# A change to a kernel

A Trainium2 kernel in raw Bass. Each change is traced through the code before it is run; then its result is given, and at the end why.

## The inputs

From the reference program:

~~~python
kernel_name = 'mk_cond_seq_d2_seqx_r4_c9cc2d'
~~~

The reference program's inputs, by name, type and shape:

~~~text
x: float32 [128, 64, 256]
itok_B_0_7: int32 [128]
itok_B_0_15: int32 [128]
L0_cond_Wi: float32 [8, 256, 1024]
L0_cond_bi: float32 [8, 1024]
L0_cond_Wo: float32 [8, 1024, 256]
L0_cond_bo: float32 [8, 256]
L0_cond_gamma: float32 [8, 256]
L0_cond_beta: float32 [8, 256]
L1_cond_down_W: float32 [64, 256]
L1_cond_down_b: float32 [64]
L1_cond_up_W: float32 [256, 64]
L1_cond_up_b: float32 [256]
L1_cond_expert_W: float32 [16, 64, 64]
L1_cond_expert_b: float32 [16, 64]
L1_cond_domain_emb: float32 [16, 64]
L1_cond_ln_gamma: float32 [256]
L1_cond_ln_beta: float32 [256]
~~~

## The kernel

This version passes the check below. Parts that the changes do not touch are left out, as marked.

~~~python
import concourse.bass as bass
from concourse import mybir
from contextlib import ExitStack
B, S, D = 128, 64, 256
E0, I = 8, 1024
E1, A = 16, 64
P = 128
KD, KI = D // P, I // P
TILES = B // 2 + E0 // 2
SLOTS = 2 * TILES
ENTRIES = E1 + 2
WCH, NCH = 512, 8
CHUNKS = E0 * NCH
QC = WCH // 2
FIRST_CHUNKS = NCH
SLOTS_W = 4
XS, HS, WS = 8.0, 8.0, 512.0
AS, CS = 8.0, 512.0
EPS0, EPS1 = 1e-12, 1e-5
LEAD = NCH
STEPS = TILES + 5
GROUP, PARTS = 32, 3
IDX_SP = 0
IDX_PE = IDX_SP + 6 * STEPS
IDX_EXP = IDX_PE + 4 * STEPS + 3
IDX_CHUNK = IDX_EXP + TILES + 2
IDX_LEN = IDX_CHUNK + E0
def build(nc, t):
    fp32, f16, i32 = mybir.dt.float32, mybir.dt.float16, mybir.dt.int32
    ALU, ACT, AX = mybir.AluOpType, mybir.ActivationFunctionType, mybir.AxisListType
    ctx = ExitStack()
    with ctx:
        def sb(name, shape, dt=fp32):
            return ctx.enter_context(nc.sbuf_tensor(name, shape, dt))
        def pb(name, shape):
            return ctx.enter_context(nc.psum_tensor(name, shape, fp32))
        def sem(name):
            return ctx.enter_context(nc.semaphore(name))
        W = [sb(f"W{c}", [P, E0, 2, 2, QC], f16) for c in range(NCH)]
        w_flat = [w[:, :, :, :, :].rearrange("p e u r q -> p (e u r q)") for w in W]
        PLACE = 2 * WCH
# ... lines 42 to 44 left out
        gb_c = sb("gb_c", [P, E0 * 2 * KD])
        lng = sb("lng", [P, D])
        lnb = sb("lnb", [P, D])
        upT = sb("upT", [P, D])
        downT = sb("downT", [P, KD, 2, A])
# ... lines 50 to 65 left out
        st1 = sb("st1", [P, 9])
        mv = sb("mv", [P, 2, 2])
        rs = sb("rs", [P, 2])
        z1 = sb("z1", [P, D])
        gb_tile = sb("gb_tile", [P, 2 * KD])
        yT = sb("yT", [P, KD, P])
        sel_tile = sb("sel_tile", [P, 4, P], f16)
        yg = sb("yg", [P, 2, D])
        a1 = sb("a1", [P, P])
        a1s = sb("a1s", [P, 2, P], f16)
# ... lines 76 to 79 left out
        def home(c, place):
            return W[c][:, place, :, :, :].rearrange("p u r q -> p (u r q)").bitcast(fp32)
        first_stage = [home(m, E0 - 2) for m in range(FIRST_CHUNKS)]
        taken = [0] * NCH
        def early(c, *shape):
            n = shape[0] if len(shape) == 1 else shape[0] * shape[1]
            a = home(c, E0 - 1)[:, taken[c]:taken[c] + n]
            taken[c] += n
            return a if len(shape) == 1 else a.rearrange("p (a b) -> p a b", b=shape[1])
        ew = [early(0, E1 // 2, A), early(1, E1 // 2, A)]
        wt = [early(2, 8, A), yg[:, :, :].rearrange("p a (b c) -> p (a b) c", c=A)]
        embb = early(3, 4, GROUP)
        oh_all = early(3, 4, GROUP)
# ... lines 93 to 99 left out
        before = early(6, SLOTS)
# ... lines 101 to 140 left out
        g_in = sem("g_in")
        ln_in = sem("ln_in")
        first_in = [sem(f"first_in{n}") for n in range(FIRST_CHUNKS)]
        w_in = [sem(f"w_in{n}") for n in range(SLOTS_W)]
# ... lines 145 to 147 left out
        CHUNK_READY, FIRST_READY, SRC_READY, TILE_READY, ALL_READY = 1, 2, 3, 4, 5
        iota_ready = sem("iota_ready")
        const_ready = sem("const_ready")
        ident_ready = sem("ident_ready")
        sort_step = sem("sort_step")
        pool_step = sem("pool_step")
        onehot_ready = sem("onehot_ready")
        counted = sem("counted")
        slots_ready = sem("slots_ready")
        src_row = sem("src_row")
        tile_rows = sem("tile_rows")
        dst_rows = sem("dst_rows")
        sel_rows = sem("sel_rows")
        cols_ready = sem("cols_ready")
        idx_ready = sem("idx_ready")
        turned = sem("turned")
        wt_ready = sem("wt_ready")
        embb_ready = sem("embb_ready")
        u_summed = sem("u_summed")
        u_ready = sem("u_ready")
        b_summed = sem("b_summed")
        b_ready = sem("b_ready")
        bo_ready = sem("bo_ready")
        parts_ready = sem("parts_ready")
        sel_ready = sem("sel_ready")
        c_round = sem("c_round")
        c_copied = sem("c_copied")
        c_hi = sem("c_hi")
        c_plain_hi = sem("c_plain_hi")
        c_plain = sem("c_plain")
        w_first_hi = sem("w_first_hi")
        w_first = sem("w_first")
        w_hi = sem("w_hi")
        w_lo = sem("w_lo")
        xhi_done = sem("xhi_done")
        x_split = sem("x_split")
        bi_done = sem("bi_done")
        s1_half = sem("s1_half")
        gelu_half = sem("gelu_half")
        hhi_half = sem("hhi_half")
        hlo_half = sem("hlo_half")
        s2_done = sem("s2_done")
        r1_done = sem("r1_done")
        st1_done = sem("st1_done")
        mv1_done = sem("mv1_done")
        rs_done = sem("rs_done")
        z1_done = sem("z1_done")
        tr_done = sem("tr_done")
        gb_done = sem("gb_done")
        yT_done = sem("yT_done")
        yg_done = sem("yg_done")
        down_done = sem("down_done")
        a1_done = sem("a1_done")
        a1_hi = sem("a1_hi")
        a1_lo = sem("a1_lo")
        sel_done = sem("sel_done")
        up_done = sem("up_done")
        r2_done = sem("r2_done")
        st2_done = sem("st2_done")
        mv2_done = sem("mv2_done")
        z2_done = sem("z2_done")
        zg_done = sem("zg_done")
        y_done = sem("y_done")
        block = ctx.enter_context(nc.Block())
        def need(eng, s, value):
            if isinstance(value, int) and value <= 0:
                return
            eng.wait_ge(s, value)
        def index(eng, at, top):
            return nc.values_load(idx[0:1, bass.ds(at, 1)], engines=[eng.engine], min_val=0, max_val=top,
                                  skip_runtime_bounds_check_because="the sorting clips every index")
        def indices(eng, at, count, top):
            return nc.values_load_multi_w_load_instructions(
                idx[0:1, bass.ds(at, count)], engines=[eng.engine], min_val=0, max_val=top,
                skip_runtime_bounds_check_because="the sorting clips every index")[1]
        HALF = [slice(0, A), slice(A, 2 * A)]
        def own(parts_n):
            return a1_own[P - parts_n:P, :].rearrange("p (b s) -> p b s", s=S)[:, 0:4:3, :]
        def exists(i):
            return not isinstance(i, int) or 0 <= i < TILES
        def run(eng, step, unroll=4, ahead=0):
            lead, mid = LEAD - ahead, CHUNKS - FIRST_CHUNKS - ahead
            for i in range(lead):
                j = i + ahead
                step(i, i % 2, i % 4, (j % NCH, (j + FIRST_CHUNKS) // NCH, j % SLOTS_W))
            tail = mid + (TILES - 2 - mid) // 4 * 4
            for begin, end, weights, times in ((lead, mid, True, unroll), (mid, tail, False, 4)):
                with eng.Fori(0, (end - begin) // times) as n:
                    i = eng.snap(n * times + begin)
                    for q in range(times):
                        step(i + q, q % 2, (begin + q) % 4,
                             (q, n + (FIRST_CHUNKS + LEAD) // NCH, (LEAD + q) % SLOTS_W) if weights else False)
            for i in range(tail, STEPS):
                step(i, i % 2, i % 4, False)
        def loads(i, parity, each):
            n = 16 * each
            return ((i - parity) // 2 + 1) * n if isinstance(i, int) else (i - parity) * (n // 2) + n
        def w_loads(i, slot_n):
            if isinstance(i, int):
                return 16 * ((i - slot_n) // SLOTS_W + 1)
            return (i - slot_n) * (16 // SLOTS_W) + 16
        FIRST_ORDER = (0, 2, 1, 3, 4, 5, 6, 7)
        @block.sync
        def _(sp):
            AHEAD = 2
            for n in range(2):
                sp.dma_start(tok_i[:, n:n + 1], t[f"itok{n}"].rearrange("(p a) -> p a", a=1)).then_inc(tok_in[n], 16)
            for n in range(2):
                sp.dma_start(ew[n][HALF[0], :, :], t["expert_W"][:, n * E1 // 2:(n + 1) * E1 // 2, :])\
                  .then_inc(expert_in, 16)
            for n in range(2):
                sp.dma_start(upT[HALF[n], :], t["up_W"]).then_inc(up_in, 16)
            for n in range(2):
                half = HALF[n]
                for k in range(KD):
                    sp.dma_start(downT[:, k, n, :], t["down_W"][k * P:k * P + P, :]).then_inc(adapter_in, 16)
                sp.dma_start(downb[half, :], t["down_b"].rearrange("(p a) -> p a", a=1)).then_inc(adapter_in, 16)
            def inside(b):
                return [nc.s_assert_within(r, 0, B - 1, skip_runtime_bounds_check_because="the sorting clips every index")
                        for r in b]
            def load_turned(b, i, parity):
                need(sp, x_split, i - 1)
                for n in range(2):
                    sp.dma_start(x_T[:, parity, :, S * n:S * n + S],
                                 t["xT"][bass.ds(b[n] * P, P), :].rearrange("p (k s) -> p k s", k=KD))\
                      .then_inc(xT_in[parity], 16)
            def load_natural(b, i, parity):
                need(sp, r1_done, i - 1)
                for n in range(2):
                    sp.dma_start(x_nat[S * n:S * n + S, parity, :], t["x"][bass.ds(b[n] * S, S), :])\
                      .then_inc(xnat_in[parity], 16)
            def load_later(j, expert, m, slot_n):
                if not isinstance(j, int) or j >= SLOTS_W:
                    sp.wait_ge(w_lo, j - (SLOTS_W - 1))
                sp.dma_start(stage[:, slot_n, :], t["w"][bass.ds((expert + m) * P, P), :]).then_inc(w_in[slot_n], 16)
            def first_chunk(place_n):
                return index(sp, IDX_CHUNK + place_n, CHUNKS - NCH)
# ... lines 285 to 293 left out
            sp.dma_start(g_t[:, :], t["gamma"].partition_broadcast(P)).then_inc(g_in, 16)
            for dst, name in ((lng, "ln_gamma"), (lnb, "ln_beta")):
                sp.dma_start(dst[:, :], t[name].partition_broadcast(P)).then_inc(ln_in, 16)
            sp.wait_ge(idx_ready, ALL_READY)
            def step(i, parity, four, weights):
                if weights:
                    if weights[0] == 0:
                        expert[0] = first_chunk(weights[1])
                    load_later(i + AHEAD, expert[0], weights[0], weights[2])
                if exists(i + 2) or exists(i - 5):
                    b = indices(sp, 6 * i + IDX_SP, 6, SLOTS - 1)
                if exists(i + 2):
                    load_turned(inside(b[2:4]), i + 2, parity)
                if exists(i - 5):
                    sp.wait_ge(y_done, i - 4)
                    for n in range(2):
                        sp.dma_start(t["out"][bass.ds(b[4 + n] * S, S), :], y[S * n:S * n + S, 1 - parity, :])\
                          .then_inc(y_out[1 - parity], 16)
                if exists(i):
                    load_natural(inside(b[0:2]), i, parity)
            run(sp, step, NCH, AHEAD)
            for n in range(2):
                sp.wait_ge(y_out[n], 16 * TILES)
        @block.gpsimd
        def _(pool):
            pool.iota(cols[:, 0:1], [[0, 1]], base=0, channel_multiplier=1,
                      allow_small_or_imprecise_dtypes=True).then_inc(iota_ready, 1)
            pool.iota(iota_g[:, :], [[1, GROUP]], base=0, channel_multiplier=0,
                      allow_small_or_imprecise_dtypes=True).then_inc(iota_ready, 1)
            pool.memset(ones[:, :], 1.0).then_inc(iota_ready, 1)
            pool.iota(below[:, :], [[1, P]], base=0, channel_multiplier=-1,
                      allow_small_or_imprecise_dtypes=True).then_inc(iota_ready, 1)
            pool.iota(iota_r[:, :], [[1, SLOTS]], base=0, channel_multiplier=0,
                      allow_small_or_imprecise_dtypes=True).then_inc(iota_ready, 1)
            pool.memset(cols[:, 1:2], 1.0).then_inc(iota_ready, 1)
            pool.memset(oh_all[:, :, :], 0.0).then_inc(iota_ready, 1)
            pool.memset(neg_half[:, 0:2], -0.5).then_inc(const_ready, 1)
            pool.memset(st1[:, 6:8], 0.0).then_inc(const_ready, 1)
            pool.memset(st1[:, 8:9], EPS0 * D).then_inc(const_ready, 1)
            pool.memset(st2[:, 6:8], 0.0).then_inc(const_ready, 1)
            pool.memset(st2[:, 8:9], EPS1 * D).then_inc(const_ready, 1)
            pool.memset(a1s[:, :, :], 0.0).then_inc(const_ready, 1)
            n_pool = [0]
            def link(ins):
                n_pool[0] += 1
                ins.then_inc(pool_step, 1)
                pool.wait_ge(pool_step, n_pool[0])
            link(pool.memset(sel9[0:E0 + 1, :, :], 0.0))
            link(pool.affine_select(out=sel9[0:E0 + 1, 0:PARTS, :], in_=sel9[0:E0 + 1, 0:PARTS, :],
                                    compare_op=ALU.not_equal, fill=1.0, base=ENTRIES,
                                    pattern=[[0, PARTS], [-1, GROUP]], channel_multiplier=1))
            link(pool.affine_select(out=sel9[0:E0 + 1, 0:PARTS, 0:ENTRIES], in_=sel9[0:E0 + 1, 0:PARTS, 0:ENTRIES],
                                    compare_op=ALU.is_ge, fill=1.0, base=E0 - 1,
                                    pattern=[[0, PARTS], [0, ENTRIES]], channel_multiplier=-1))
            link(pool.memset(embb[HALF[0], :, :], 0.0))
            link(pool.memset(parts[:, :], 0.0))
            link(pool.memset(bo_parts[:, :], 0.0))
            pool.wait_ge(emb_in, 2 * 16)
            def thrice(a):
                return a.unsqueeze(1).to_broadcast([a.shape[0], PARTS, a.shape[1]])
            link(pool.tensor_tensor(embb[HALF[0], 0:PARTS, 0:E1], thrice(exb[HALF[0], :]), thrice(emb[HALF[0], :]),
                                    ALU.add))
            link(pool.tensor_copy(embb[HALF[0], 0:PARTS, E1:E1 + 1], thrice(emb[HALF[0], 0:1])))
            pool.tensor_copy(embb[HALF[0], 0:PARTS, E1 + 1:E1 + 2], thrice(emb[HALF[0], E1 - 1:E1]))\
                .then_inc(embb_ready, 1)
            def split_rows(whole, left, half, dst):
                for n in range(PARTS):
                    high = half[:, n * D:n * D + D]
                    link(pool.tensor_copy(high, whole if n == 0 else left))
                    at = slice(GROUP * n, GROUP * n + GROUP)
                    link(pool.tensor_copy(dst[at, :], high[at, :]))
                    if n < PARTS - 1:
                        link(pool.tensor_tensor(left, whole if n == 0 else left, high, ALU.subtract))
            pool.wait_ge(b_ready, 1)
            split_rows(b_s[:, :], b_rest, b_16, bo_parts)
            pool.sem_inc(bo_ready, 1)
            pool.wait_ge(idx_ready, TILE_READY)
            pool.wait_ge(cols_in, 2 * 16)
            def gather_bi(e, i, parity):
                need(pool, gelu_half, 2 * i - 2)
                pool.tensor_copy(bi_tile[:, parity, :], bi_c[:, bass.ds(e * KI, KI)]).then_inc(bi_done, 1)
            gather_bi(index(pool, IDX_EXP, E0 - 1), 0, 0)
            def step(i, parity, four, weights):
                e_third, e_before, _, _, e_next = indices(pool, i + (IDX_EXP - 3), 5, E0 - 1)
                if exists(i - 5):
                    last = y[:, 1 - parity, :]
                    pool.wait_ge(z2_done, i - 4)
                    if isinstance(i, int) and i == 5:
                        pool.wait_ge(ln_in, 2 * 16)
                    pool.tensor_tensor(last, last, lng[:, :], ALU.mult).then_inc(zg_done, 1)
                    pool.wait_ge(zg_done, i - 4)
                    pool.tensor_tensor(last, last, lnb[:, :], ALU.add).then_inc(y_done, 1)
                if exists(i - 3):
                    if isinstance(i, int) and i == 3:
                        pool.wait_ge(g_in, 16)
                    pool.wait_ge(z1_done, i - 2)
                    pool.tensor_tensor(yg[:, 1 - parity, :], z1[:, :], g_t[:, bass.ds(e_third * D, D)], ALU.mult)\
                        .then_inc(yg_done, 1)
                both = slice(0 if exists(i - 2) else 1, 2 if exists(i - 4) else 1)
                if exists(i - 2) or exists(i - 4):
                    if exists(i - 2):
                        pool.wait_ge(mv1_done, i - 1)
                    if exists(i - 4):
                        pool.wait_ge(mv2_done, i - 3)
                    pool.tensor_tensor(rs[:, both], mv[:, both, 1], neg_half[:, both], ALU.pow).then_inc(rs_done, 1)
                if exists(i - 2):
                    need(pool, yT_done, i - 2)
                    pool.tensor_copy(gb_tile[:, :], gb_c[:, bass.ds(e_before * 2 * KD, 2 * KD)]).then_inc(gb_done, 1)
                if exists(i):
                    if isinstance(i, int) and i == 0:
                        pool.wait_ge(sel_ready, 1)
                    need(pool, up_done, i - 3)
                    pool.tensor_copy(sel_tile[:, four, :].rearrange("p (n s) -> p n s", n=2),
                                     sel[:, bass.ds(2 * i, 2)].unsqueeze(2).to_broadcast([P, 2, S]))\
                        .then_inc(sel_done, 1)
                if exists(i + 1):
                    gather_bi(e_next, i + 1, 1 - parity)
                if isinstance(i, int) and i == 1:
                    pool.wait_ge(u_ready, 1)
                    pool.wait_ge(w_first, 1)
                    split_rows(u_s[:, :], rest[:, :], part_16, parts)
                    pool.sem_inc(parts_ready, 1)
            run(pool, step)
        @block.scalar
        def _(act):
            def high(out, place_n, staged):
                return nc.scalar.activation(W[out][:, bass.ds(place_n, 1), :, 0, :],
                                            staged.rearrange("p (a u q) -> p a u q", a=1, u=2), ACT.Copy, scale=WS)
            act.dma_start(exb[HALF[0], :], t["expert_b"]).then_inc(emb_in, 16)
            act.dma_start(emb[HALF[0], :], t["emb"]).then_inc(emb_in, 16)
            act.dma_start(bo_rows, t["bo"].rearrange("(e d) -> e d", d=D)).then_inc(bo_in, 16)
            act.dma_start(rows9[0:E0, :], t["beta"].rearrange("(e d) -> e d", d=D)).then_inc(rows_in, 16)
            act.dma_start(rows9[E0:E0 + 1, :], t["up_b"].rearrange("(a d) -> a d", a=1)).then_inc(rows_in, 16)
            act.dma_start(bi_c[:, :], t["bi"]).then_inc(cols_in, 16)
            act.dma_start(gb_c[:, :], t["gb"]).then_inc(cols_in, 16)
            act.wait_ge(const_ready, 6)
            nc.scalar.activation(neg_half[:, 2:3], neg_half[:, 0:1], ACT.Gelu)
            act.wait_ge(turned, 1)
            for n in range(2):
                four = ph_flat[1][:, n * 4 * A:(n + 1) * 4 * A].rearrange("p (a b) -> p a b", b=A)
                nc.scalar.copy(wt[n].rearrange("p (a t) b -> p a t b", t=2),
                               four.unsqueeze(2).to_broadcast([P, 4, 2, A])).then_inc(wt_ready, 1)
            def copy_round(r, banks):
                for n in range(2):
                    act.wait_ge(c_round, 2 * r + n + 1)
                    nc.scalar.activation(ctab[:, 4 * r + n:4 * r + n + 3:2, 0, :],
                                         banks[n].rearrange("p (a d) -> p a d", d=D), ACT.Copy, scale=CS)\
                        .then_inc(c_hi, 1)
            act.wait_ge(b_summed, 1)
            nc.scalar.copy(b_s[:, :], ph_flat[0][:, 0:D]).then_inc(b_ready, 1)
            act.wait_ge(idx_ready, FIRST_READY)
            b = indices(act, IDX_SP, 2, B - 1)
            for n in range(2):
                act.dma_start(x_T[:, 0, :, S * n:S * n + S],
                              t["xT"][bass.ds(b[n] * P, P), :].rearrange("p (k s) -> p k s", k=KD))\
                   .then_inc(xT_in[0], 16)
            both = [ph_flat[1][:, 0:WCH], ph_flat[1][:, WCH:2 * WCH]]
            copy_round(0, both)
            def high_x(i, parity):
                act.wait_ge(xT_in[parity], loads(i, parity, 2))
                need(act, s1_half, 2 * i - 2)
                nc.scalar.activation(x_hi[:, parity, :, :], x_T[:, parity, :, :], ACT.Copy, scale=XS)\
                    .then_inc(xhi_done, 1)
# ... lines 457 to 467 left out
            def gelu(i, parity, half):
                if half == 0:
                    act.wait_ge(bi_done, i + 1)
                act.wait_ge(s1_half, 2 * i + (half + 1))
                need(act, hlo_half, 2 * i + (half - 1))
                for c in range(half * KI // 2, (half + 1) * KI // 2):
                    ins = nc.scalar.activation(h[:, c, :], p_h[parity][:, c, :], ACT.Gelu,
                                               bias=bi_tile[:, parity, c:c + 1], scale=1.0 / (XS * WS))
                ins.then_inc(gelu_half, 1)
            def high_h(i, parity, half):
                cols_h = slice(half * KI // 2, (half + 1) * KI // 2)
                act.wait_ge(gelu_half, 2 * i + (half + 1))
                nc.scalar.activation(h_hi[:, parity, cols_h, :], h[:, cols_h, :], ACT.Copy, scale=HS)\
                    .then_inc(hhi_half, 1)
            def step(i, parity, four, weights):
                if exists(i + 1):
                    high_x(i + 1, 1 - parity)
                if weights:
                    act.wait_ge(w_in[weights[2]], w_loads(i, weights[2]))
                    high(weights[0], weights[1], stage[:, weights[2], :]).then_inc(w_hi, 1)
                if exists(i - 3):
                    act.wait_ge(down_done, i - 2)
                    need(act, a1_lo, i - 3)
                    if isinstance(i, int) and i == 3:
                        act.wait_ge(adapter_in, 6 * 16)
                    nc.scalar.activation(a1[:, :], p_d[:, 0:P], ACT.Gelu, bias=downb[:, :]).then_inc(a1_done, 1)
                    act.wait_ge(a1_done, i - 2)
                    need(act, up_done, i - 3)
                    nc.scalar.activation(own(P), a1[:, :].rearrange("p (n s) -> p n s", n=2), ACT.Copy, scale=AS)\
                        .then_inc(a1_hi, 1)
                if exists(i):
                    gelu(i, parity, 0)
                    high_h(i, parity, 0)
                    gelu(i, parity, 1)
                if isinstance(i, int) and i < 2:
                    copy_round(2 + i, [p_t[:, :], p_d[:, :]])
                if exists(i - 2):
                    act.wait_ge(tr_done, i - 1)
                    act.wait_ge(gb_done, i - 1)
                    for k in range(KD):
                        ins = nc.scalar.activation(yT[:, k, :], p_t[:, k * P:k * P + P], ACT.Identity,
                                                   bias=gb_tile[:, KD + k:KD + k + 1], scale=gb_tile[:, k:k + 1])
                    ins.then_inc(yT_done, 1)
                if exists(i):
                    high_h(i, parity, 1)
            run(act, step, NCH)
        @block.vector
        def _(dve):
            n_sort = [0]
            def link(ins):
                n_sort[0] += 1
                ins.then_inc(sort_step, 1)
                dve.wait_ge(sort_step, n_sort[0])
            v = nc.vector
            def wide(a):
                return a.unsqueeze(2).to_broadcast([a.shape[0], a.shape[1], E0])
            def rows(a, n):
                return a.unsqueeze(1).to_broadcast([a.shape[0], n, a.shape[1]])
# ... lines 526 to 532 left out
            link(v.tensor_copy(tok[:, 0:1], tok_i[:, 0:1]))
            link(v.tensor_scalar(tmp[:, 0:1], tok[:, 0:1], 0.0, float(E0), ALU.is_lt, ALU.mult))
            link(v.tensor_tensor(tmp[:, 1:2], tok[:, 0:1], tmp[:, 0:1], ALU.add))
            link(v.tensor_scalar(cols[:, 3:4], tmp[:, 1:2], 0.0, float(E0 - 1), ALU.max, ALU.min))
            v.tensor_scalar(onehot[:, :], iota_e, cols[:, 3:4], None, ALU.is_equal).then_inc(onehot_ready, 1)
            dve.wait_ge(tok_in[1], 16)
            link(v.tensor_copy(tok[:, 1:2], tok_i[:, 1:2]))
            link(v.tensor_scalar(tmp[:, 2:3], tok[:, 1:2], -1.0, float(E1), ALU.max, ALU.min))
            link(v.tensor_scalar(tmp[:, 0:1], tmp[:, 2:3], 0.0, float(E1 + 1), ALU.is_lt, ALU.mult))
            link(v.tensor_scalar(tmp[:, 1:2], tmp[:, 2:3], float(E1), None, ALU.is_ge))
            link(v.tensor_tensor(tmp[:, 3:4], tmp[:, 2:3], tmp[:, 0:1], ALU.add))
            link(v.tensor_tensor(tmp[:, 2:3], tmp[:, 3:4], tmp[:, 1:2], ALU.add))
            link(v.tensor_scalar(cols[:, 2:3], tmp[:, 2:3], 2.0 * D, None, ALU.mult))
            dve.wait_ge(counted, 1)
            link(v.tensor_scalar(count_i[:, :], p_u[:, 0:E0], 1.0, None, ALU.add))
            link(v.tensor_scalar(even_i[:, :], count_i[:, :], 2 * B - 2, None, ALU.bitwise_and))
            link(v.tensor_copy(two_pairs[:, :], even_i[:, :]))
            link(v.scalar_tensor_tensor(key[:, :], two_pairs[:, :], float(E0), iota_e, ALU.mult, ALU.subtract))
            link(v.tensor_tensor(ahead[:, :, :], rows(key[:, :], E0), wide(key[:, :]), ALU.is_gt))
            link(v.tensor_reduce(place[:, :], ahead[:, :, :], AX.X, ALU.add))
            link(v.tensor_tensor(cube[0:1, :, :], rows(place[0:1, :], E0), wide(iota_e[0:1, :]), ALU.is_equal))
            link(v.tensor_tensor(cube[0:1, :, :], cube[0:1, :, :], rows(iota_e[0:1, :], E0), ALU.mult))
            link(v.tensor_reduce(ord_f[:, :], cube[0:1, :, :], AX.X, ALU.add))
            v.tensor_scalar(idx[:, IDX_CHUNK:IDX_LEN], ord_f[:, :], float(NCH), None, ALU.mult).then_inc(idx_ready, 1)
            link(v.tensor_tensor(cube[:, :, :], ahead[:, :, :], rows(two_pairs[:, :], E0), ALU.mult))
            link(v.tensor_reduce(first[:, :], cube[:, :, :], AX.X, ALU.add))
            dve.wait_ge(counted, 2)
            link(v.tensor_tensor(where[:, :], first[:, :], p_o[:, 0:E0], ALU.add))
            link(v.tensor_tensor(where[:, :], where[:, :], onehot[:, :], ALU.mult))
            link(v.tensor_reduce(slot[:, :], where[:, :], AX.X, ALU.add))
            v.tensor_scalar(at_slot[:, :], iota_r[:, :], slot[:, :], None, ALU.is_equal).then_inc(slots_ready, 1)
            v.tensor_scalar(before[:, :], iota_r[:, :], slot[:, :], None, ALU.is_gt).then_inc(cols_ready, 1)
            link(v.scalar_tensor_tensor(placed[:, :], place[:, :], float(PLACE), onehot[:, :], ALU.mult, ALU.mult))
            v.tensor_reduce(cols[:, 4:5], placed[:, :], AX.X, ALU.add).then_inc(cols_ready, 1)
            dve.wait_ge(src_row, 1)
            sp_idx = idx[:, IDX_SP:IDX_PE].rearrange("a (t r) -> a t r", r=6)
            src = p_t[0:1, 0:SLOTS].rearrange("a (t n) -> a t n", n=2)
            v.tensor_copy(sp_idx[:, 0:TILES, 0:2], src).then_inc(idx_ready, 1)
            v.tensor_copy(sp_idx[:, 0:TILES - 2, 2:4], src[:, 2:TILES, :]).then_inc(idx_ready, 1)
            iota_d = rows(iota_g[:, 0:ENTRIES], PARTS)
            v.tensor_scalar(oh_all[:, 0:PARTS, 0:ENTRIES], iota_d, tmp[:, 2:3], AS * CS, ALU.is_equal,
                            ALU.mult)\
                .then_inc(cols_ready, 1)
            v.tensor_scalar(oh_all[:, 0:PARTS, ENTRIES:ENTRIES + E0], rows(onehot[:, :], PARTS), AS * CS, None,
                            ALU.mult).then_inc(cols_ready, 1)
            dve.wait_ge(tile_rows, 1)
            pe_idx = idx[:, IDX_PE:IDX_PE + 4 * STEPS].rearrange("a (t r) -> a t r", r=4)
            v.tensor_copy(pe_idx[:, 4:TILES + 4, 2:4], p_d[0:1, 0:SLOTS].rearrange("a (t n) -> a t n", n=2))\
                .then_inc(sort_step, 1)
            by_tile = p_d[0:1, SLOTS:3 * SLOTS].rearrange("a (r t n) -> a r t n", r=2, n=2)
            v.tensor_copy(idx[:, IDX_EXP:IDX_EXP + TILES], by_tile[:, 0, :, 0]).then_inc(sort_step, 1)
            for n in range(2):
                v.tensor_copy(pe_idx[:, n:TILES + n, 1 - n], by_tile[:, 1, :, 0]).then_inc(sort_step, 1)
            n_sort[0] += 4
            dve.wait_ge(sort_step, n_sort[0])
# ... lines 588 to 590 left out
            def low_x(i, parity):
                dve.wait_ge(xhi_done, i + 1)
                v.scalar_tensor_tensor(x_lo[:, parity, :, :], x_T[:, parity, :, :], XS, x_hi[:, parity, :, :],
                                       ALU.mult, ALU.subtract).then_inc(x_split, 1)
            def low(out, place_n, staged):
                return v.scalar_tensor_tensor(W[out][:, bass.ds(place_n, 1), :, 1, :],
                                              staged.rearrange("p (a u q) -> p a u q", a=1, u=2),
                                              WS, W[out][:, bass.ds(place_n, 1), :, 0, :], ALU.mult, ALU.subtract)
            def low_round(r, banks):
                for n in range(2):
                    dve.wait_ge(c_hi, 2 * r + n + 1)
                    e = slice(4 * r + n, 4 * r + n + 3, 2)
                    v.scalar_tensor_tensor(ctab[:, e, 1, :], banks[n].rearrange("p (a d) -> p a d", d=D), CS,
                                           ctab[:, e, 0, :], ALU.mult, ALU.subtract).then_inc(c_copied, 1)
            both = [ph_flat[1][:, 0:WCH], ph_flat[1][:, WCH:2 * WCH]]
            for n, m in enumerate(FIRST_ORDER):
                if n == 2:
                    low_x(0, 0)
                dve.wait_ge(w_first_hi, n + 1)
                low(m, 0, first_stage[m]).then_inc(w_first, 1)
                if n == 3:
                    low_round(0, both)
            dve.wait_ge(c_plain_hi, 1)
            v.scalar_tensor_tensor(ctab[:, E1:ENTRIES, 1, :], rows(upT[:, :], 2), CS, ctab[:, E1:ENTRIES, 0, :],
                                   ALU.mult, ALU.subtract).then_inc(c_plain, 1)
            low_round(1, both)
            dve.wait_ge(dst_rows, 1)
            link(v.tensor_tensor(row, iota_r[0:1, :], p_u[0:1, SLOTS:2 * SLOTS], ALU.subtract))
            link(v.tensor_scalar(empty, p_u[0:1, 0:SLOTS], -1.0, 1.0, ALU.mult, ALU.add))
            link(v.scalar_tensor_tensor(row, row, float(B), empty, ALU.add, ALU.mult))
            v.tensor_tensor(sp_idx[:, 5:TILES + 5, 4:6], row.rearrange("a (t n) -> a t n", n=2),
                            p_u[0:1, 2 * SLOTS:3 * SLOTS].rearrange("a (t n) -> a t n", n=2), ALU.add)\
                .then_inc(idx_ready, 1)
            def split_h(i, parity, half):
                cols_h = slice(half * KI // 2, (half + 1) * KI // 2)
                dve.wait_ge(hhi_half, 2 * i + (half + 1))
                v.scalar_tensor_tensor(h_lo[:, parity, cols_h, :], h[:, cols_h, :], HS, h_hi[:, parity, cols_h, :],
                                       ALU.mult, ALU.subtract).then_inc(hlo_half, 1)
            def step(i, parity, four, weights):
                if isinstance(i, int) and i == 0:
                    dve.wait_ge(bo_ready, 1)
                if exists(i - 2):
                    dve.wait_ge(s2_done, i - 1)
                    dve.wait_ge(xnat_in[parity], loads(i - 2, parity, 2))
                    v.scalar_tensor_tensor(r1[:, :], p_o[:, 0:D], 1.0 / (HS * WS), x_nat[:, parity, :],
                                           ALU.mult, ALU.add).then_inc(r1_done, 1)
                    dve.wait_ge(r1_done, i - 1)
                    v.bn_stats(st1[:, 0:6], r1[:, :]).then_inc(st1_done, 1)
                    dve.wait_ge(st1_done, i - 1)
                if exists(i - 4):
                    dve.wait_ge(up_done, i - 3)
                    dve.wait_ge(yg_done, i - 3)
                    v.scalar_tensor_tensor(yg[:, parity, :], p_u[:, 0:D], 1.0 / (AS * CS), yg[:, parity, :],
                                           ALU.mult, ALU.add).then_inc(r2_done, 1)
                    dve.wait_ge(r2_done, i - 3)
                    v.bn_stats(st2[:, 0:6], yg[:, parity, :]).then_inc(st2_done, 1)
                if exists(i - 2):
                    v.bn_aggr(mv[:, 0, :], st1[:, :]).then_inc(mv1_done, 1)
                if exists(i - 4):
                    dve.wait_ge(st2_done, i - 3)
                if exists(i - 3):
                    dve.wait_ge(a1_hi, i - 2)
                    v.scalar_tensor_tensor(own(S), a1[S:P, :].rearrange("p (n s) -> p n s", n=2), AS, own(S),
                                           ALU.mult, ALU.subtract).then_inc(a1_lo, 1)
                if exists(i - 4):
                    v.bn_aggr(mv[:, 1, :], st2[:, :]).then_inc(mv2_done, 1)
                if exists(i - 1):
                    split_h(i - 1, 1 - parity, 1)
                if exists(i - 2):
                    dve.wait_ge(rs_done, i - 1)
                    need(dve, tr_done, i - 2)
                    need(dve, yg_done, i - 2)
                    v.tensor_scalar(z1[:, :], r1[:, :], mv[:, 0, 0:1], rs[:, 0:1], ALU.subtract, ALU.mult)\
                        .then_inc(z1_done, 1)
                if exists(i - 4):
                    dve.wait_ge(rs_done, i - 1)
                    if not isinstance(i, int) or i >= 6:
                        dve.wait_ge(y_out[parity], loads(i - 6, parity, 2))
                    v.tensor_scalar(y[:, parity, :], yg[:, parity, :], mv[:, 1, 0:1], rs[:, 1:2],
                                    ALU.subtract, ALU.mult).then_inc(z2_done, 1)
                if exists(i + 1):
                    low_x(i + 1, 1 - parity)
                if weights:
                    dve.wait_ge(w_hi, i + 1)
                    low(weights[0], weights[1], stage[:, weights[2], :]).then_inc(w_lo, 1)
                if exists(i):
                    split_h(i, parity, 0)
                if isinstance(i, int) and i < 2:
                    low_round(2 + i, [p_t[:, :], p_d[:, :]])
            run(dve, step, NCH)
        @block.tensor
        def _(pe):
            mm = nc.tensor.matmul
            UP_AT, DOWN_AT, TR_AT = 0, 2, 4
            PLACE_TOP, DOMAIN_TOP = (E0 - 1) * PLACE, (ENTRIES - 1) * 2 * D
            pe.wait_ge(onehot_ready, 1)
            pe.wait_ge(iota_ready, 7)
            mm(p_u[:, 0:E0], ones[:, :], onehot[:, :], start=True, stop=True).then_inc(counted, 1)
            mm(p_o[:, 0:E0], below[:, :], onehot[:, :], start=True, stop=True).then_inc(counted, 1)
            pe.wait_ge(expert_in, 2 * 16)
            pe.wait_ge(ident_ready, 1)
            for j in range(E1 // 2):
                two = ew[j // 4][HALF[0], 2 * (j % 4):2 * (j % 4) + 2, :].rearrange("p e o -> p (e o)")
                ins = nc.tensor.transpose(ph_flat[1][:, j * A:j * A + A], two, ident[HALF[0], 0:A])
            ins.then_inc(turned, 1)
            pe.wait_ge(pool_step, 3)
            pe.wait_ge(bo_in, 16)
            mm(ph_flat[0][:, 0:D], sel9[0:E0, :, :].rearrange("p a b -> p (a b)"), bo_rows, start=True, stop=True)\
                .then_inc(b_summed, 1)
            pe.wait_ge(slots_ready, 1)
            mm(p_t[0:1, 0:SLOTS], cols[:, 0:1], at_slot[:, :], start=True, stop=True).then_inc(src_row, 1)
            def c_tables(r, banks):
                for j in range(2 * r, 2 * r + 2):
                    for n in range(2):
                        both = wt[j // 4][HALF[n], 2 * (j % 4):2 * (j % 4) + 2, :].rearrange("p a b -> p (a b)")
                        ins = mm(banks[n][:, (j % 2) * D:(j % 2) * D + D], both, upT[HALF[n], :], start=True, stop=True)
                        if j == 2 * r + 1:
                            ins.then_inc(c_round, 1)
            pe.wait_ge(cols_ready, 4)
            for n, c in enumerate((2, 3, 4)):
                ins = mm(p_d[0:1, n * SLOTS:n * SLOTS + SLOTS], cols[:, c:c + 1], at_slot[:, :], start=True, stop=True)
            ins.then_inc(tile_rows, 1)
            mm(p_o[:, 0:SLOTS], oh_all.rearrange("p a b -> p (a b)"), at_slot[:, :], start=True, stop=True)\
                .then_inc(sel_rows, 1)
            mm(p_u[0:1, 0:SLOTS], cols[:, 1:2], at_slot[:, :], start=True, stop=True)
            mm(p_u[0:1, SLOTS:2 * SLOTS], cols[:, 1:2], before[:, :], start=True, stop=True)
            mm(p_u[0:1, 2 * SLOTS:3 * SLOTS], cols[:, 0:1], at_slot[:, :], start=True, stop=True).then_inc(dst_rows, 1)
            pe.wait_ge(wt_ready, 2)
            pe.wait_ge(up_in, 2 * 16)
            both = [ph_flat[1][:, 0:WCH], ph_flat[1][:, WCH:2 * WCH]]
            c_tables(0, both)
            pe.wait_ge(embb_ready, 1)
            pe.wait_ge(pool_step, 8)
            pe.wait_ge(rows_in, 2 * 16)
            mm(p_t[:, D:2 * D], embb[HALF[0], :, :].rearrange("p a b -> p (a b)"), upT[HALF[0], :],
               start=True, stop=False)
            mm(p_t[:, D:2 * D], sel9[0:E0 + 1, :, :].rearrange("p a b -> p (a b)"), rows9[0:E0 + 1, :],
               start=False, stop=True).then_inc(u_summed, 1)
            pe.wait_ge(c_copied, 2)
            c_tables(1, both)
            def first_weights(place_reg, c, k):
                chunk, at = w_flat[k * 2 + c // 4], c % 4 // 2 * WCH + c % 2 * P
                return chunk[:, bass.ds(place_reg + at, P)], chunk[:, bass.ds(place_reg + (at + QC), P)]
            def second_weights(place_reg, j):
                chunk, at = w_flat[NCH // 2 + j // 2], j % 2 * WCH
                return chunk[:, bass.ds(place_reg + at, D)], chunk[:, bass.ds(place_reg + (at + D), D)]
            def first_addresses(place_reg, cs):
                for k in range(KD):
                    for c in cs:
                        for part in first_weights(place_reg, c, k):
                            pe.lower_ap(part, for_matmul_weights=True)
            def second_addresses(place_reg, js):
                for j in js:
                    for part in second_weights(place_reg, j):
                        pe.lower_ap(part)
            def first_product(parity, place_reg, c):
                for k in range(KD):
                    hi, lo = first_weights(place_reg, c, k)
                    mm(p_h[parity][:, c, :], hi, x_hi[:, parity, k, :], start=(k == 0), stop=False)
                    mm(p_h[parity][:, c, :], hi, x_lo[:, parity, k, :], start=False, stop=False)
                    ins = mm(p_h[parity][:, c, :], lo, x_hi[:, parity, k, :], start=False, stop=(k == KD - 1))
                return ins
            def second_product(parity, place_reg, j):
                hi, lo = second_weights(place_reg, j)
                mm(p_o[:, 0:D], h_hi[:, parity, j, :], hi, start=False, stop=False)
                mm(p_o[:, 0:D], h_hi[:, parity, j, :], lo, start=False, stop=False)
                return mm(p_o[:, 0:D], h_lo[:, parity, j, :], hi, start=False, stop=(j == KI - 1))
            def step(i, parity, four, weights):
                def down():
                    pe.wait_ge(yT_done, i - 2)
                    if isinstance(i, int) and i == 3:
                        pe.wait_ge(adapter_in, 6 * 16)
                    for k in range(KD):
                        ins = mm(p_d[:, 0:P], downT[:, k, :, :], yT[:, k, :], start=(k == 0), stop=(k == KD - 1))
                    ins.then_inc(down_done, 1)
                def up():
                    if isinstance(i, int) and i == 4:
                        pe.wait_ge(parts_ready, 1)
                        pe.wait_ge(c_plain, 1)
                    need(pe, r2_done, i - 4)
                    pe.wait_ge(sel_done, i - 3)
                    mm(p_u[:, 0:D], sel_tile[:, four, :], parts[:, :], start=True, stop=False)
                    pe.wait_ge(a1_lo, i - 3)
                    for n in range(2):
                        for part in range(2):
                            ins = mm(p_u[:, 0:D], a1s[:, n, :], up_weights(n, part), start=False,
                                     stop=(n == 1 and part == 1))
                    ins.then_inc(up_done, 1)
                def transpose():
                    pe.wait_ge(z1_done, i - 1)
                    for k in range(KD):
                        ins = nc.tensor.transpose(p_t[:, k * P:k * P + P], z1[:, k * P:k * P + P], ident[:, :])
                    ins.then_inc(tr_done, 1)
                def up_weights(n, part):
                    return ctab_flat[:, bass.ds(domains[n] + part * D, D)]
# ... lines 786 to 788 left out
                if exists(i):
                    first_addresses(here, range(2))
                    pe.wait_ge(x_split, i + 1)
                    if isinstance(i, int) and i == 1:
                        pe.wait_ge(c_copied, 4)
                for c in range(KI):
                    if exists(i):
                        if isinstance(i, int) and i == 0 and c in (0, 4):
                            pe.wait_ge(w_first, c // 2 + 2)
                        if c in (1, 3, 5):
# ... lines 799 to 802 left out
                    if exists(i - 1):
                        if c in (2, 4):
                            second_addresses(there, range(2 * c - 4, 2 * c))
                    if c == UP_AT and exists(i - 4):
                        for n in range(2):
                            for part in range(2):
                                pe.lower_ap(up_weights(n, part))
                        up()
                    if c == DOWN_AT and exists(i - 3):
                        down()
                if isinstance(i, int) and i == 0:
                    pe.wait_ge(u_ready, 1)
                    pe.wait_ge(idx_ready, TILE_READY)
                    c_tables(2, [p_t[:, :], p_d[:, :]])
                if isinstance(i, int) and i == 1:
                    pe.wait_ge(c_copied, 6)
                    c_tables(3, [p_t[:, :], p_d[:, :]])
                if isinstance(i, int) and i == 2:
                    pe.wait_ge(c_copied, 8)
                if exists(i - 1):
                    if isinstance(i, int) and i == 1:
                        pe.wait_ge(w_first, FIRST_CHUNKS)
                    elif weights:
                        pe.wait_ge(w_lo, i - 1)
                    else:
                        pe.wait_ge(w_lo, CHUNKS - FIRST_CHUNKS)
                    pe.wait_ge(hlo_half, 2 * i - 1)
                    need(pe, r1_done, i - 1)
                    pe.wait_ge(sel_done, i)
                    if isinstance(i, int) and i == 1:
                        pe.wait_ge(bo_ready, 1)
                    mm(p_o[:, 0:D], sel_tile[:, (four + 3) % 4, :], bo_parts[:, :], start=True, stop=False)
                for j in range(KI):
                    if j == TR_AT and exists(i - 2):
                        transpose()
                    if exists(i - 1):
                        if j == KI // 2:
                            pe.wait_ge(hlo_half, 2 * i)
                        ins = second_product(1 - parity, there, j)
                        if j == KI - 1:
# ... lines 843 to 845 left out
def kernel(x, itok_B_0_7, itok_B_0_15, L0_cond_Wi, L0_cond_bi, L0_cond_Wo, L0_cond_bo, L0_cond_gamma,
# ... lines 847 to 879 left out
    for name, a in arrays.items():
        a = np.ascontiguousarray(a)
        fed[f"in_{name}"] = a
        t[name] = nc.dram_tensor(f"in_{name}", a.shape, mybir.dt.from_np(a.dtype), kind="ExternalInput").ap()
    t["out"] = nc.dram_tensor("out", (SLOTS * S, D), mybir.dt.float32, kind="ExternalOutput").ap()
# ... lines 885 to 888 left out
~~~

## The check

Each version is built for the chip and then run in the instruction-level simulator with its race detector on. The run must end, and the outputs must be finite and agree with the reference within bounds. A version can fail by a data race, a semaphore race, a deadlock, NaN or inf, wrong values, a read of memory that it has not written, or a refusal by the build. The simulator fills memory that was never written with NaN and refuses most reads of bytes that still belong to an earlier tile.

## Change 1, to the kernel above

~~~diff
--- before.py
+++ after.py
@@ -205,8 +205,7 @@
         r2_done = sem("r2_done")
         st2_done = sem("st2_done")
         mv2_done = sem("mv2_done")
-        z2_done = sem("z2_done")
-        zg_done = sem("zg_done")
+        t2_done = sem("t2_done")
         y_done = sem("y_done")
         block = ctx.enter_context(nc.Block())
         def need(eng, s, value):
@@ -375,18 +374,12 @@
             gather_bi(index(pool, IDX_EXP, E0 - 1), 0, 0)
             def step(i, parity, four, weights):
                 e_third, e_before, _, _, e_next = indices(pool, i + (IDX_EXP - 3), 5, E0 - 1)
-                if exists(i - 5):
-                    last = y[:, 1 - parity, :]
-                    pool.wait_ge(z2_done, i - 4)
-                    if isinstance(i, int) and i == 5:
-                        pool.wait_ge(ln_in, 2 * 16)
-                    pool.tensor_tensor(last, last, lng[:, :], ALU.mult).then_inc(zg_done, 1)
-                    pool.wait_ge(zg_done, i - 4)
-                    pool.tensor_tensor(last, last, lnb[:, :], ALU.add).then_inc(y_done, 1)
                 if exists(i - 3):
                     if isinstance(i, int) and i == 3:
                         pool.wait_ge(g_in, 16)
                     pool.wait_ge(z1_done, i - 2)
+                    pool.wait_ge(hlo_half, 2 * min(i, TILES) - 1 if isinstance(i, int) else 2 * i - 1)
+                    need(pool, t2_done, i - 5)
                     pool.tensor_tensor(yg[:, 1 - parity, :], z1[:, :], g_t[:, bass.ds(e_third * D, D)], ALU.mult)\
                         .then_inc(yg_done, 1)
                 both = slice(0 if exists(i - 2) else 1, 2 if exists(i - 4) else 1)
@@ -654,6 +647,12 @@
                                            ALU.mult, ALU.subtract).then_inc(a1_lo, 1)
                 if exists(i - 4):
                     v.bn_aggr(mv[:, 1, :], st2[:, :]).then_inc(mv2_done, 1)
+                if exists(i - 4):
+                    if isinstance(i, int) and i == 4:
+                        dve.wait_ge(ln_in, 2 * 16)
+                    dve.wait_ge(mv2_done, i - 3)
+                    v.scalar_tensor_tensor(yg[:, parity, :], yg[:, parity, :], mv[:, 1, 0:1], lng[:, :],
+                                           ALU.subtract, ALU.mult).then_inc(t2_done, 1)
                 if exists(i - 1):
                     split_h(i - 1, 1 - parity, 1)
                 if exists(i - 2):
@@ -663,11 +662,11 @@
                     v.tensor_scalar(z1[:, :], r1[:, :], mv[:, 0, 0:1], rs[:, 0:1], ALU.subtract, ALU.mult)\
                         .then_inc(z1_done, 1)
                 if exists(i - 4):
-                    dve.wait_ge(rs_done, i - 1)
+                    dve.wait_ge(t2_done, i - 3)
                     if not isinstance(i, int) or i >= 6:
                         dve.wait_ge(y_out[parity], loads(i - 6, parity, 2))
-                    v.tensor_scalar(y[:, parity, :], yg[:, parity, :], mv[:, 1, 0:1], rs[:, 1:2],
-                                    ALU.subtract, ALU.mult).then_inc(z2_done, 1)
+                    v.scalar_tensor_tensor(y[:, parity, :], yg[:, parity, :], rs[:, 1:2], lnb[:, :],
+                                           ALU.mult, ALU.add).then_inc(y_done, 1)
                 if exists(i + 1):
                     low_x(i + 1, 1 - parity)
                 if weights:
~~~

### Trace

1. The hunks, in order.
 - Semaphores: `z2_done` and `zg_done` go, `t2_done` comes.
 - Pool `step`: the two-instruction tail on `y[:, 1 - parity, :]` (times `lng`, plus `lnb`) goes, with its waits on `z2_done`, `ln_in`, `zg_done` and its increments of `zg_done`, `y_done`.
 - Pool `step`, `exists(i - 3)`: before the write of `yg[:, 1 - parity, :]` come waits on `hlo_half` and `t2_done`.
 - DVE `step`, `exists(i - 4)`: a new in-place `scalar_tensor_tensor` on `yg[:, parity, :]`, reading `mv[:, 1, 0:1]` and `lng`, incrementing `t2_done`.
 - DVE `step`, `y` write: `dve.wait_ge(rs_done, i - 1)` becomes `dve.wait_ge(t2_done, i - 3)`; the instruction now reads `yg`, `rs[:, 1:2]`, `lnb` and increments `y_done`.

2. Constants. TILES = 64 + 4 = 68, STEPS = 73, CHUNKS = 64, mid = 56, tail = 56 + (66 - 56) // 4 * 4 = 64. Steps 0 to 7 and 64 to 72 are unrolled with integer i; 8 to 63 run in the loops, where `exists` is always true.

3. Arithmetic and operands. Old: ((yg - mean) * rstd) * lng + lnb. New: ((yg - mean) * lng) * rstd + lnb. Same value up to rounding. Each new instruction has SBUF tensors [128, 256] and a [128, 1] fp32 scalar, all starting at partition 0. The Trainium skill's Vector engine page lists a hang for two SBUF inputs starting in different quadrants; here both start in quadrant 0. The form is legal.

4. Do `lng` and `lnb` arrive before the first read? `ln_in` gets 16 twice from SP before its main loop; DVE waits for 32 at i == 4, the first trip of `exists(i - 4)`. Later DVE reads follow that wait. Closed.

5. Can the new `hlo_half` wait hang? DVE step 0 makes `split_h(0, 0)` (count 1); step i makes `split_h(i-1, 1)` (2i) and then, near its end, `split_h(i, 0)` (2i + 1). Pool step i asks 2i - 1, reached at the end of DVE step i - 1: at i = 3 it asks 5, given by step 2. At i = 69 and 70, `min` asks 135, given by step 67; the final total is 136. DVE step i - 1 needs `rs_done` i - 2 from Pool step i - 1, already past. For `t2_done`, Pool step i asks i - 5, the tile i - 6 of DVE step i - 2. No cycle appears.

6. `y` and its outgoing DMA. DVE writes `y[:, parity, :]` at step i after `y_out[parity]` covers tile i - 6. `y_done` reaches i - 3 at step i, and SP waits i - 4 one step later. The count keeps one increment per tile. No trouble here.

7. In-place chain on `yg` within DVE. `r2_done`, `st2_done` and `mv2_done` i - 3 are waited on before the new instruction, and `t2_done` i - 3 before the `y` write. `lng` is not written again. Each read-after-write has its wait, as the skill's Vector page says a same-engine read requires.

8. What orders Pool's overwrite of `yg` after DVE's last read of that half? Pool step i writes tile i - 3 in half 1 - parity; the earlier tile there is i - 5, which DVE reads in the `y` instruction of step i - 1. The removed `pool.wait_ge(z2_done, i - 4)` waited for exactly that read. Replacements: `z1_done` i - 2 is the z1 of DVE step i - 1, issued before that step's `y`; `t2_done` i - 5 covers only tile i - 6; `hlo_half` 2i - 1 is `split_h(i - 1, 0)`, issued after the `y` instruction in step i - 1. The skill calls the Vector queue strict FIFO, so in a middle trip, i = 20, `hlo_half` 39 is met by the split that ends DVE step 19, behind its `y`. At i = 68, 135 comes from step 67, again behind its `y`.

9. The same at i = 69. Parity is 1, Pool writes `yg[:, 0, :]` for tile 66. The reader is DVE step 68, parity 0, tile 64. `split_h(68, 0)` does not exist, so the wait is 2 * 68 - 1 = 135, already met in step 67. `z1_done` 67 is met by step 68's z1, ahead of its `y`. `t2_done` 64 covers tile 63, of step 67. Does any other Pool wait cover it? Earlier, in Pool step 68, `mv1_done` 67 and `mv2_done` 65 both precede the `y` in DVE step 68, and `gather_bi` and `sel_tile` are past their range. Nothing orders the Pool write after the read of `yg[:, 0, :]`. i = 70 repeats it on half 1: `z1_done` 68 is met by step 69's z1 (tile 67), still ahead of that step's `y`.

10. The removed `rs_done` wait. In steps 4 to 69 the z1 block of the same step still has `dve.wait_ge(rs_done, i - 1)` under `exists(i - 2)`, ahead of the `y` instruction, so `rs[:, 1:2]` is ordered. For i = 70, i - 2 = 68 does not exist, while i - 4 = 66 does. Pool step 70 writes `rs[:, 1:2]` after `mv2_done` 67, with `both = slice(1, 2)`. DVE step 70 issues its aggregate, then waits only on `mv2_done` 67, `t2_done` 67 and `y_out[0]`, and reads `rs[:, 1:2]`. The first two are its own increments; `y_out` belongs to tile 64. `a1_hi` 68 is ScalarE's increment, and of Pool's work it rests only on that of earlier Pool steps. So Pool's write and DVE's read are unordered at i = 70, and again at 71 with tile 67.

11. Other users of `rs_done`: none printed, so no semaphore race follows. Left out partly: kernel lines in the PE step and set-up; they issue on PE and cannot make DVE or Pool wait, whose step bodies are printed whole.

12. Ranking. Values are right in the main loop and no hang is found. In the unrolled tail two unordered pairs exist on every schedule: `yg` at i = 69 (Pool write against DVE read), met first, then `rs[:, 1:2]` at i = 70 and 71. Both are in SBUF and missing an ordering edge; a stale rstd would also give wrong numbers, but the race should be reported first. The forecast is a data race.

Verdict before the run: it fails with a data race (chance of passing: 4 in 100).

### Result

The version failed with a data race.

~~~text
RaceCondition: Single-core race (core 0)
WRITE(yg) without proper synchronization with prior op READ(yg) which is DVE instruction #983, but this WRITE is only synchronized with DVE instructions through #982.
Prior Instruction I-4992 : DVE TensorScalarPtr wait:S[y_out0]>=1024 out=[dt.float32@y_set:[[512, 128], [1, 256]]] in=[dt.float32@yg_set:[[512, 128], [1, 256]], dt.float32@rs_set+1:[[2, 128], [1, 1]], dt.float32@lnb_set:[[256, 128], [1, 256]]] op0=AluOpType.mult reverse0=False op1=AluOpType.add reverse1=False apply_transpose=False is_tensor_scalar_addr=False is_scalar_tensor_tensor=True is_tensor_tensor_scan=False negate_second_output=False  update:S[y_done]++1
Current Instruction I-2786 :  PL TensorTensor out=[dt.float32@yg_set:[[512, 128], [1, 256]]] in=[dt.float32@z1_set:[[256, 128], [1, 256]], dt.float32@g_t_set:R[Pool_tmp_2791][[2048, 128], [1, 256]]] op=AluOpType.mult  update:S[yg_done]++1
~~~

## Trying a fix

Step 9 found it: the prior read's `y_out0` wait of 1024 is `loads(62, 0, 2)`, so #983 is the `y` instruction of DVE step 68; the Pool write, ordered through #982, belongs to step 69. Pool must wait on `y_done`; step 10's `rs_done` wait must return.

~~~diff
--- before.py
+++ after.py
@@ -379,6 +379,5 @@
                         pool.wait_ge(g_in, 16)
                     pool.wait_ge(z1_done, i - 2)
-                    pool.wait_ge(hlo_half, 2 * min(i, TILES) - 1 if isinstance(i, int) else 2 * i - 1)
-                    need(pool, t2_done, i - 5)
+                    need(pool, y_done, i - 4)
                     pool.tensor_tensor(yg[:, 1 - parity, :], z1[:, :], g_t[:, bass.ds(e_third * D, D)], ALU.mult)\
                         .then_inc(yg_done, 1)
@@ -663,4 +662,5 @@
                         .then_inc(z1_done, 1)
                 if exists(i - 4):
+                    dve.wait_ge(rs_done, i - 1)
                     dve.wait_ge(t2_done, i - 3)
                     if not isinstance(i, int) or i >= 6:
~~~

At Pool step i, `y_done` i - 4 covers tile i - 5, the last read of the half being overwritten, at every i up to 70. `rs_done` i - 1 orders the new `rs` before `y`, and the read of `mv` before the next aggregate. The main risk is a deadlock: `y` at DVE step i - 1 needs only Pool step i - 1, and Pool's `rs` write needs the aggregate issued before `y`, so no cycle appears. Chance of passing: 92 in 100.

The patched version passed the check.

The run confirms the two edits together; neither was tested alone, nor was the patched version run on a chip. They cure the fault and keep the tail on DVE. `y_done` makes the dropped `t2_done` wait needless; through step 69 the `rs_done` wait repeats the z1 block's. The forecast's "needs only Pool step i - 1" is false: `y` also waits on `y_out`, which SP's outgoing DMAs raise.

## Why change 1 failed

The rule, from the message and the code, is that a write must be ordered after the read of the bytes it replaces. Before the change `pool.wait_ge(z2_done, i - 4)` did that, since the reader itself incremented it. The Trainium skill's architecture page says engines run independently and unsynchronised access is a real hazard. By the code, Pool on a chip could overwrite `yg` while DVE still waits on `y_out`, and `y` would then take the wrong tile's values; this was not run.

The trace in hindsight. The forecast was right, and step 9 decided it.

Step 2 is false for SP: "Steps 0 to 7 and 64 to 72 are unrolled". With `AHEAD` 2, SP unrolls 0 to 5 and 66 to 72 (lead 6, mid 54, tail 66).

Step 11 is false: left-out lines "issue on PE". Left-out lines also stand inside the sync, scalar and vector blocks, though outside the printed DVE and Pool `step` bodies.

Step 10's second race, on `rs[:, 1:2]` at i = 70 and 71, holds by the code, but the message names only `yg`. The patched version closes it with `dve.wait_ge(rs_done, i - 1)`; no run showed it alone.

Step 12 counts "two unordered pairs" and misses a third that the removed `rs_done` wait opened. Pool step 70 reads `mv[:, 1, 1]` for its `rs`, and the `bn_aggr` of DVE step 71 overwrites `mv[:, 1, :]`. Of Pool step 70, DVE has then waited only for `yg_done` 68, which is incremented before that read. The restored wait at i = 70 orders this pair too.

To carry over. When a wait on a buffer's reader is replaced by a wait on a later instruction of the same engine, check the unrolled last steps, where that later instruction may no longer exist and a clipped count is already met.
